# A change to a kernel

A Trainium2 kernel in raw Bass. Each change is traced through the code before it is run; then its result is given, and at the end why.

## The inputs

From the reference program:

~~~python
kernel_name = 'mk_prb_d1_jaxref_r4_4993da'
_drawn_inputs = setup_inputs
def setup_inputs(seed: int=0):
    np.random.seed(seed)
    _w = jnp.asarray
    def _L0_attn_setup():
        import jax, jax.numpy as jnp
        import numpy as np
        EMBED_DIM = 256
        NUM_HEADS = 16
        HEAD_DIM = EMBED_DIM // NUM_HEADS
        LN_EPS = 1e-05
        def _layernorm(x, g, b):
            mu = jnp.mean(x, axis=-1, keepdims=True)
            var = jnp.mean(jnp.square(x - mu), axis=-1, keepdims=True)
            return (x - mu) * jax.lax.rsqrt(var + LN_EPS) * g + b
        key = jax.random.key(seed)
        ks = jax.random.split(key, 5)
        N, L, C = (32, 577, EMBED_DIM)
        x = jax.random.normal(ks[0], (N, L, C), dtype=jnp.float32)
        ln1_g = jnp.ones((C,), dtype=jnp.float32)
        ln1_b = jnp.zeros((C,), dtype=jnp.float32)
        w_in = jax.random.normal(ks[1], (3 * C, C), dtype=jnp.float32) * C ** (-0.5)
        b_in = jax.random.normal(ks[2], (3 * C,), dtype=jnp.float32) * 0.02
        w_out = jax.random.normal(ks[3], (C, C), dtype=jnp.float32) * C ** (-0.5)
        b_out = jax.random.normal(ks[4], (C,), dtype=jnp.float32) * 0.02
        return {'x': x, 'ln1_g': ln1_g, 'ln1_b': ln1_b, 'w_in': w_in, 'b_in': b_in, 'w_out': w_out, 'b_out': b_out}
    _L0_attn_in = _L0_attn_setup()
    def _L0_ffn_setup():
        import jax, jax.numpy as jnp
        import numpy as np
        EMB = 256
        FF = 4 * EMB
        def _ternary(w):
            scale = jnp.maximum(jnp.mean(jnp.abs(w)), 1e-08)
            w_t = jnp.clip(jnp.round(w / scale), -1.0, 1.0)
            return w + jax.lax.stop_gradient(w_t - w)
        key = jax.random.key(seed)
        kx, k1, k2, kb1, kb2 = jax.random.split(key, 5)
        x = jax.random.normal(kx, (4, 512, EMB), dtype=jnp.float32)
        lim1 = 1.0 / np.sqrt(EMB)
        lim2 = 1.0 / np.sqrt(FF)
        W1 = jax.random.uniform(k1, (FF, EMB), jnp.float32, -lim1, lim1)
        b1 = jax.random.uniform(kb1, (FF,), jnp.float32, -lim1, lim1)
        W2 = jax.random.uniform(k2, (EMB, FF), jnp.float32, -lim2, lim2)
        b2 = jax.random.uniform(kb2, (EMB,), jnp.float32, -lim2, lim2)
        return {'x': x, 'W1': W1, 'b1': b1, 'W2': W2, 'b2': b2}
    _L0_ffn_in = _L0_ffn_setup()
    _d = {'L0_attn_x': _L0_attn_in['x'], 'L0_attn_ln1_g': _L0_attn_in['ln1_g'], 'L0_attn_ln1_b': _L0_attn_in['ln1_b'], 'L0_attn_w_in': _L0_attn_in['w_in'], 'L0_attn_b_in': _L0_attn_in['b_in'], 'L0_attn_w_out': _L0_attn_in['w_out'], 'L0_attn_b_out': _L0_attn_in['b_out'], 'L0_ffn_W1': _L0_ffn_in['W1'], 'L0_ffn_b1': _L0_ffn_in['b1'], 'L0_ffn_W2': _L0_ffn_in['W2'], 'L0_ffn_b2': _L0_ffn_in['b2']}
    _x0 = _d['L0_attn_x']
    _d['L0_attn_x'] = jax.random.normal(jax.random.fold_in(jax.random.key(seed), 1), (2, 2048, 256), dtype=_x0.dtype)
    del _x0
    return _d
def setup_inputs(seed=0):
    import zlib
    import numpy as np
    out = dict(_drawn_inputs(seed))
    spreads = {'L0_attn_ln1_g': (1.0, 0.6), 'L0_attn_ln1_b': (0.0, 0.8)}
    factors = {'L0_attn_w_in': 8.0,
     'L0_attn_b_in': 8.0,
     'L0_attn_w_out': 8.0,
     'L0_attn_b_out': 64.0,
     'L0_ffn_b1': 25.32,
     'L0_ffn_b2': 64.0}
    for name, (base, spread) in spreads.items():
        noise = np.random.default_rng([zlib.crc32(name.encode()), seed]).standard_normal(out[name].shape)
        drawn = base * np.exp(spread * noise) if base else spread * noise
        out[name] = jnp.asarray(drawn.astype(out[name].dtype))
    for name, factor in factors.items():
        out[name] = (out[name] * factor).astype(out[name].dtype)
    return out
~~~

## The kernel

This version passes the check below. Parts that the changes do not touch are left out, as marked.

~~~python
from contextlib import ExitStack
import concourse.bass as bass
from concourse import mybir
F32 = mybir.dt.float32
F16 = mybir.dt.float16
I32 = mybir.dt.int32
ALU = mybir.AluOpType
ACT = mybir.ActivationFunctionType
AX = mybir.AxisListType
ds = bass.ds
P = 128
EPS = 1e-5
BANK = 512
ROT = 3
ROWS = 48
KROWS = 50
TILE = 64
TOP = 2.0 ** 12
SHIFT = 2.0 ** 15
EXPONENT = 0x7F800000
XS = 256.0
HTOP = 2.0 ** 14
AHEAD = 2
STEPS = 4
WARM = 16
PERIOD = "BBAPBBAPBBAPBBAP"
def wait(eng, sem, value):
    if not isinstance(value, int) or value > 0:
        eng.wait_ge(sem, value)
def attention_ffn(nc, x, cols, rows, w_qv, w_o, w_1, w_2, ident, out):
    NB, L, C = x.shape
    FF = w_1.shape[1] // (C // P)
    D = 16
    H = C // D
    NH = NB * H
    KC = C // P
    KF = FF // P
    NBLK = L // P
    NCH = L // BANK
    TG = BANK // P
    NT = NB * L // P
    NG = NT // TG
    HC = P // D
    NPER = NBLK // 2
    NA = NBLK * (NCH // 2)
    NE = NBLK * NCH
    W = 2 * BANK
    HALF = BANK // 2
    SCALE = 1.0 / float(D) ** 0.5
    assert NCH == 4 and NB == 2 and NH > 2 * ROT
    x_v = x.rearrange("b (g p t) c -> (b g) p t c", t=TG, p=P)
    out_v = out.rearrange("b (g p t) c -> (b g) p t c", t=TG, p=P)
    q_dram = nc.dram_tensor("q_parts", (2, C, NB * L), F16, kind="Internal").ap()
    o_dram = nc.dram_tensor("o_heads", (NH, NCH, 2 * D, BANK), F32, kind="Internal").ap()
    f_dram = nc.dram_tensor("norm_factors", (NG, BANK), F32, kind="Internal").ap()
    r_dram = nc.dram_tensor("o_recip", (NH, NCH, BANK), F32, kind="Internal").ap()
    ctx = ExitStack()
    with ctx:
        def sb(name, shape, dt=F32):
            return ctx.enter_context(nc.sbuf_tensor(name, shape, dt))
        def sem(name):
            return ctx.enter_context(nc.semaphore(name))
# ... lines 63 to 68 left out
        w1 = sb("w1", [P, KC * FF])
        w2 = sb("w2", [P, KF * C])
        w1t = sb("w1_ternary", [P, KC, FF], F16)
        w2t = sb("w2_ternary", [P, KF, C], F16)
        idf = sb("ident_f32", [P, P])
        idh = sb("ident_f16", [P, P], F16)
        ones = sb("ones", [P, P])
        col = sb("columns", [P, 3 * KC + KF])
        g_col, b_col, bq_col = (col[:, n * KC:(n + 1) * KC] for n in range(3))
        b1_col = col[:, 3 * KC:3 * KC + KF]
        row = sb("rows", [P, 4, C])
        bq_row, bv_row, bo_row, b2_row = (row[:, n, :] for n in range(4))
        bias_row = sb("bias_row", [P, C])
        wabs = sb("wabs", [P, 2])
        b1abs = sb("b1_abs", [P, KF + 1])
        thr = sb("thr", [P, 2])
        half = sb("half", [P, 2])
# ... lines 86 to 135 left out
        qp = sb("q_split", [P, KC, 2, BANK], F16)
        hid = sb("hidden", [P, KF, BANK])
        below = below_sb[:, :, :].rearrange("p i n -> p (i n)")
        scratch = [scr[:, n, :].rearrange("p (k c) -> p k c", k=KC) for n in range(4)]
        absq, absv, wqs, wvs = scratch
        wos, abso = absq, absv
        hp = [w[:, :].bitcast(F16).rearrange("p (f n) -> p f n", f=KF) for w in (w1, w2)]
        resid = sb("resid", [P, NT, C])
        v_all = sb("v_all", [P, NT, C])
# ... lines 145 to 155 left out
        def flat(t):
            return t[:, :, :].rearrange("p a b -> p (a b)")
        def f32(t, n):
            return flat(t).bitcast(F32)[:, n * BANK:(n + 1) * BANK]
# ... lines 160 to 165 left out
        NTILE = NT0 + NCH
        HR = P - D
        o_tile = [below_sb[:, n, :] for n in range(4)]
        r_tile = [scr[:, n, :] for n in range(4)]
        o_rest = [flat(t)[0:HR, n * BANK:(n + 1) * BANK] for t in (xn, qt) for n in range(2)]
        r_rest = [f32(t, n)[0:HR, :] for t in (w1t, w2t) for n in range(2)]
        on = [hid[:, n, :].bitcast(F16).rearrange("p (s n) -> p s n", s=2) for n in range(NT0)] + [x1, x2] + on_k
        on_rest = [scr[0:HR, n, :].bitcast(F16).rearrange("p (s n) -> p s n", s=2) for n in range(NCH)]
        o_last = [qp[:, k, :, :].rearrange("p s n -> p (s n)").bitcast(F32) for k in range(2)]
        def o_parts(g, k):
            if g < NCH:
                return on[KC * g + k]
            return on_rest[g - NCH] if k else on[NT0 + g - NCH]
        ps = ctx.enter_context(nc.psum_tensor("ps", [P, 8 * BANK], F32))
        def bank(b, n=1):
            return ps[:, b * BANK:(b + n) * BANK]
        tr_x = [bank(0), bank(1)]
        pq = [bank(4), bank(5)]
        pf = [bank(6), bank(7)]
        bound_q, bound_v, b_wv = pq[0][:, 0:C], pq[0][:, C:2 * C], pq[1][:, 0:C]
        total = [pf[0][:, 0:1], tr_x[0][:, 0:1]]
        bound_o = tr_x[1][:, 0:C]
        b_wq, sum_b1 = pq[1][:, C:C + KC], pq[1][:, C + KC:C + KC + 1]
# ... lines 189 to 192 left out
        py = [bank(2), bank(3)]
# ... lines 194 to 231 left out
        s_h = sem("hidden_psum")
        s_g = sem("gelu_done")
        s_h1 = sem("hidden_part1")
        s_h2 = sem("hidden_part2")
        s_f = sem("ffn_psum")
        s_ra = sem("resid_ffn_added")
        s_ld = [sem(f"head_loaded{i}") for i in range(ROT)]
# ... lines 239 to 272 left out
        BETWEEN = (1, 3, 5)
        EARLY = 6
        def tile(c):
            return TILE * (c % 2)
        def a_step(eng, h, v, a):
            pair = pa[a % 2]
            wait(eng, s_r, NA * h + a - 1)
            blk = a // 2
            for j in range(2):
                c = 2 * (a % 2) + j
                r = tile(c)
                mm = eng.matmul(pair[:, j * BANK:(j + 1) * BANK], key[v][r:r + ROWS, blk * P:(blk + 1) * P],
                                qry[v][r:r + ROWS, c * BANK:(c + 1) * BANK], start=True, stop=True)
            mm.then_inc(s_a, 1)
        MAX_AT = 56
        EVAC_AT = 3
        TURNS = NE + 1
        assert ROT * TURNS % len(pb) == 0
        def ring_bank(k, i, last):
            return pb[(TURNS * k + i + (i >= MAX_AT and not last)) % len(pb)]
        def max_bank(k):
            return pb[(TURNS * ((k + ROT - 1) % ROT) + MAX_AT) % len(pb)][:, 0:P // 2].bitcast(F16)
        def max_transpose(eng, h, k):
            eng.wait_ge(s_mp, 2 * h + 2)
            wait(eng, s_e, NE * (h - 1) + MAX_AT - len(pb) + 1)
            eng.transpose(max_bank(k)[0:2 * NBLK, 0:P], max_split[:, :, :].rearrange("p s k -> p (s k)"), idh[:, :]).then_inc(s_mt, 1)
        def pv_half(eng, h, kb, x):
            whole = kb in (0, NBLK - 1)
            if whole and x == 0:
                return
            if x == 0 or whole:
# ... lines 304 to 306 left out
                if kb == 0:
                    wait(eng, s_o, h)
            c0, c1 = (0, BANK) if whole else (x * HALF, (x + 1) * HALF)
            for c in range(NCH):
                mm = eng.matmul(pv[32 * c:32 * c + 2 * D, c0:c1], vst[:, kb, :],
                                prob[kb % 2][:, c * BANK + c0:c * BANK + c1], start=(kb == 0), stop=(kb == NBLK - 1))
            if x:
                mm.then_inc(s_pv, 1)
        def b_chunk(eng, h, v, kb, c):
            i = NCH * kb + c
# ... lines 317 to 320 left out
            elif MAX_AT <= i < MAX_AT + len(pb) - 1:
                eng.wait_ge(s_e, NE * h + i - len(pb) + 2)
            else:
                wait(eng, s_e, NE * h + i - len(pb) + 1)
            r = tile(c)
            eng.matmul(ring_bank(v, i, False), key[v][r:r + KROWS, kb * P:(kb + 1) * P],
                       qry[v][r:r + KROWS, c * BANK:(c + 1) * BANK], start=True, stop=True).then_inc(s_b, 1)
        def pe_head(eng, j, k):
            h = j * ROT + k
            first = h == 0
            left = NH - 1 - h
            i, kb, x = 0, -1, 0
            for q in range(NPER):
                steps = iter([(1 if q + AHEAD < NPER else 2, STEPS * ((q + AHEAD) % NPER) + n) for n in range(STEPS)])
                for what in PERIOD:
                    if what == "B":
# ... lines 337 to 340 left out
                    elif what == "P":
                        if kb >= 0:
                            pv_half(eng, h, kb, x)
                        elif not first:
                            pv_half(eng, h - 1, NBLK - 1, x)
                        kb, x = kb + x, 1 - x
                    else:
                        ahead, a = next(steps)
                        if left >= ahead:
# ... lines 350 to 352 left out
        def last_at(n):
            return [m for m in range(NBLK) if min(m // TG * TG + TG + 1 + m % TG, NBLK) == n]
        def last_chunk(eng, i):
            h, v = NH - 1, (NH - 1) % ROT
            kb, c = i % NBLK, i // NBLK
            if i == 0:
                eng.wait_ge(s_mr, 32 * (h + 1))
            eng.wait_ge(s_e, NE * h + i - len(pb) + 1)
            r = tile(i)
            eng.matmul(ring_bank(v, i, True), key[v][r:r + KROWS, kb * P:(kb + 1) * P],
                       qry[v][r:r + KROWS, c * BANK:(c + 1) * BANK], start=True, stop=True).then_inc(s_b, 1)
        def pv_block(eng, n):
            h, c, k0 = NH - 1, n // TG, n % TG * NCH
            eng.wait_ge(s_e, NE * h + NCH * (n + 1))
            if n == 0 or n == 2:
                eng.wait_ge(s_vs, 2 * h + 1 + n // 2)
            if k0 == 0:
                eng.wait_ge(s_o, h + max(0, c - 1))
            for j in range(NCH):
                mm = eng.matmul(pv_last[c % 2][32 * j:32 * j + 2 * D, :], vst[:, k0 + j, :],
                                prob[n % 2][:, j * BANK:(j + 1) * BANK], start=(k0 == 0), stop=(k0 == NBLK - NCH))
            mm.then_inc(s_pv, 1)
        def project(eng, n, j):
            g, t = n // 2, 2 * (n % 2) + j
            if j == 0:
                if n == 0:
                    eng.wait_ge(s_op, 1)
                if g < NCH:
                    eng.wait_ge(s_on, 3 * KC * (g + 1))
                else:
                    eng.wait_ge(s_on, 3 * (NT0 + g - NCH + 1))
                    eng.wait_ge(s_kn, g - NCH + 1)
                wait(eng, s_yd, n - 1)
            terms = [(k, a, b) for k in range(KC) for a, b in ((0, 0), (1, 0), (0, 1))]
            for m, (k, a, b) in enumerate(terms):
                rows = HR if g >= NCH and k else P
                mm = eng.matmul(py[n % 2][:, j * C:(j + 1) * C], o_parts(g, k)[0:rows, a, t * P:(t + 1) * P],
                                wop[0:rows, b, k, :], start=(m == 0), stop=(m == len(terms) - 1))
            if j:
                mm.then_inc(s_y, 1)
        def project_last(eng, m):
            c, t = m // TG, m % TG
            eng.wait_ge(s_o, NH + c)
            if m < 3 * TG:
                wait(eng, s_ld2, m)
            eng.matmul(pl[m][:, 0:C + 1], o_last[c % 2][:, t * P:(t + 1) * P], wl[:, :], start=True, stop=True).then_inc(s_yl, 1)
        def pe_last(eng):
            eng.wait_ge(s_r, NA * NH)
            eng.wait_ge(s_wl, 16 * 2 * NCH)
            for n in range(NBLK):
                for j in range(2):
                    last_chunk(eng, NCH * n + j)
                if n:
                    pv_block(eng, n - 1)
                else:
                    pv_half(eng, NH - 2, NBLK - 1, 1)
                for j in range(2, NCH):
# ... lines 410 to 417 left out
        NPC = 4
        block = ctx.enter_context(nc.Block())
        @block.sync
        def _(sp):
            def load_x(g):
                sp.dma_start(resid[:, g * TG:(g + 1) * TG, :], x_v[g]).then_inc(s_x[g], 16)
# ... lines 424 to 428 left out
            def store_factors(g):
                sp.wait_ge(s_fc, 2 * (g + 1))
                sp.dma_start(f_dram[g].rearrange("(t p) -> p t", p=P), f_col[:, g % 2, :], allow_slow_non_contiguous=True).then_inc(s_fs, 16)
            def load_factors(g):
                sp.wait_ge(s_fs, 16 * (g + 1))
                wait(sp, s_qf, KC * g)
                sp.dma_start(f_row[:, :], f_dram[g:g + 1, :].to_broadcast((P, BANK))).then_inc(s_fl, 16)
# ... lines 436 to 451 left out
            def store_q(g):
                if g + 1 < NG:
                    load_factors(g + 1)
                sp.wait_ge(s_q2, KC * (g + 1))
                for k in range(KC):
                    sp.dma_start(q_dram[:, k * P:(k + 1) * P, g * BANK:(g + 1) * BANK].rearrange("s p n -> p s n"),
                                 qp[:, k, :, :]).then_inc(s_qs, 16)
                if g + 2 < NG:
                    store_factors(g + 2)
            def load_head(h, v):
                b, hh = h // H, h % H
                src = q_dram[:, ds(hh * D, D), ds(b * L, L)]
                for r in (0, TILE):
                    sp.dma_start(key[v][r:r + 2 * D, :], src).then_inc(s_ld[v], 16)
                    sp.dma_start(key[v][r + 2 * D:r + 3 * D, :], src[0]).then_inc(s_ld[v], 16)
                    sp.dma_start(qry[v][r:r + 2 * D, :], src[0:1].to_broadcast((2, D, L))).then_inc(s_ld[v], 16)
                    sp.dma_start(qry[v][r + 2 * D:r + 3 * D, :], src[1]).then_inc(s_ld[v], 16)
            def max_rows_in(h, v):
                sp.wait_ge(s_mc, h + 1)
                for r in (0, TILE):
                    sp.dma_start(qry[v][r + ROWS:r + KROWS, :].rearrange("s (k p) -> s k p", p=P), max_rows[:, :]).then_inc(s_mr, 16)
            def store_o(h):
                sp.wait_ge(s_o, h + 1)
                sp.dma_start(o_dram[h].rearrange("c r n -> (c r) n"), o_sb[:, :]).then_inc(s_os, 16)
# ... lines 476 to 486 left out
            def sums_in(n):
                h0, h1 = pieces[n]
                sp.wait_ge(s_os, 16 * h1)
                sp.dma_start(sums[n], o_dram[h0:h1, :, D, :].rearrange("h c n -> (h c) n")).then_inc(s_sl, 16)
            def recip_out(n):
                h0, h1 = pieces[n]
                sp.wait_ge(s_rc, n + 1)
                sp.dma_start(r_dram[h0:h1].rearrange("h c n -> (h c) n"), rsum[n]).then_inc(s_rw, 16)
            def load_pair(j):
                sp.wait_ge(s_rw, 16 if KC * j < NT0 else 32)
                wait(sp, s_on, 3 * 2 * (j - 1))
                for n in range(2 * j, 2 * j + 2):
                    h0, c = (n % KC * HC, n // KC) if n < NT0 else (H, n - NT0)
                    sp.dma_start(o_tile[n % 4], o_dram[h0:h0 + HC, c, 0:D, :]).then_inc(s_ol[j % 2], 16)
                    sp.dma_start(r_tile[n % 4],
                                 r_dram[h0:h0 + HC, c:c + 1, :].to_broadcast((HC, D, BANK))).then_inc(s_ol[j % 2], 16)
            def load_rest(j, t, src):
                sp.dma_start(t, src).then_inc(s_kl[j], 16)
            PIECE_AT = {H + 1: 0, H + HC + 1: 1}
            PAIR_AT = {H + 4 + j: j for j in range(NT0 // 2)}
# ... lines 507 to 528 left out
            for g in range(NG):
                rows = [(0, TG)] if g + 1 < NG else [(t, t + 1) for t in range(TG)]
                sp.wait_ge(s_yd, 2 * (g + 1))
                for t0, t1 in rows:
                    wait(sp, s_ld2, TG * (g - NCH) + t1 if g >= NCH else 0)
                    sp.dma_start(out_v[g][:, t0:t1, :], resid[:, g * TG + t0:g * TG + t1, :]).then_inc(s_out, 16)
            sp.wait_ge(s_out, 16 * (NG - 1 + TG))
        @block.gpsimd
        def _(pool):
            sets = [(expo[:, :, :], -0.5), (vst[:, :, :], 1.0), (unit[:, :], 1.0 / SHIFT),
                    (key[0][TILE // 2:TILE, :], SHIFT)]
            for n, (dst, value) in enumerate(sets):
                pool.memset(dst, value).then_inc(s_pc, 1)
                pool.wait_ge(s_pc, n + 1)
            pool.memset(wl[:, :], 0.0).then_inc(s_wz, 1)
            def rsqrt(g):
                pool.wait_ge(s_ln, 4 * g + 3)
                pool.tensor_tensor(rstd[:, :, :], veps[:, :, :], expo[:, :, :], ALU.pow).then_inc(s_rs, 1)
            rsqrt(0)
            pool.wait_ge(s_row, 16)
            pool.tensor_tensor(bias_row[:, :], bo_row, b2_row, ALU.add).then_inc(s_row, 1)
            for g in range(1, NG):
                rsqrt(g)
            def add_bias(g):
                pool.wait_ge(s_ra, 2 * (g + 1))
                for t in range(g * TG, (g + 1) * TG):
                    last = pool.tensor_tensor(resid[:, t, :], resid[:, t, :], bias_row[:, :], ALU.add)
                last.then_inc(s_xb, 1)
            def stage(h, n):
                b, hh = h // H, h % H
                k0 = n * NBLK // 2
                pool.tensor_copy(vst[:, k0:k0 + NBLK // 2, 0:D],
                                 v_all[:, ds(b * NBLK + k0, NBLK // 2), ds(hh * D, D)]).then_inc(s_vs, 1)
            def split_max(h):
                pool.wait_ge(s_m, h + 1)
                wait(pool, s_mt, h)
                pool.tensor_tensor(max_split[:, 0, :], neg_max[:, :], unit[:, :], ALU.mult)
                pool.tensor_tensor(max_rest[:, :], neg_max[:, :], unit[:, :], ALU.mult).then_inc(s_mp, 1)
                pool.wait_ge(s_mp, 2 * h + 1)
                pool.tensor_tensor(max_split[:, 1, :], max_rest[:, :], max_split[:, 0, :], ALU.subtract).then_inc(s_mp, 1)
            pool.wait_ge(s_vd, 2 * NG // NB)
            stage(0, 0)
            stage(0, 1)
            split_max(0)
            pool.wait_ge(s_row, 17)
            for g in range(NG):
                add_bias(g)
            pool.wait_ge(s_vd, 2 * NG)
            def normalise(j):
                pool.wait_ge(s_ol[j % 2], 64 * (j // 2 + 1))
                for n in range(2 * j, 2 * j + 2):
                    o = o_tile[n % 4]
                    pool.tensor_tensor(o, o, r_tile[n % 4], ALU.mult).then_inc(s_on, 1)
                    pool.wait_ge(s_on, 3 * n + 1)
                    pool.tensor_copy(on[n][:, 0, :], o).then_inc(s_on, 1)
                    pool.wait_ge(s_on, 3 * n + 2)
                    pool.tensor_tensor(on[n][:, 1, :], o, on[n][:, 0, :], ALU.subtract).then_inc(s_on, 1)
            PAIR_AT = {H + 5 + j: j for j in range(NT0 // 2)}
            PAIR_AT.update({H + HC + 5 + j: NT0 // 2 + j for j in range((NTILE - NT0) // 2)})
            for h in range(1, NH):
                pool.wait_ge(s_pv, NBLK * h - NBLK // 2)
                stage(h, 0)
                split_max(h)
                pool.wait_ge(s_pv, NBLK * h)
                stage(h, 1)
                if h in PAIR_AT:
                    normalise(PAIR_AT[h])
        @block.vector
        def _(dve):
            dve.memset(ones[:, :], 1.0).then_inc(s_c, 1)
            def ternary(j, src, dst):
# ... lines 600 to 603 left out
                dve.wait_ge(s_wd, n + 1)
                dve.tensor_scalar(half[:, j:j + 1], thr[:, j:j + 1], 0.5, None, ALU.mult)
                dve.tensor_scalar(nhalf[:, j:j + 1], thr[:, j:j + 1], -0.5, None, ALU.mult).then_inc(s_wd, 1)
                dve.wait_ge(s_wd, n + 2)
                dve.tensor_scalar(below, src[:, :], nhalf[:, j:j + 1], None, ALU.is_lt).then_inc(s_wd, 1)
                dve.wait_ge(s_wd, n + 3)
                dve.scalar_tensor_tensor(out=dst[:, :, :].rearrange("p k n -> p (k n)"), in0=src[:, :],
                                         scalar=half[:, j:j + 1], in1=below, op0=ALU.is_gt,
                                         op1=ALU.subtract).then_inc(s_wd, 1)
            def stats_of(g):
# ... lines 614 to 624 left out
                wait(dve, s_rs, g)
                dve.tensor_scalar(veps[:, 0, :], mv[:, :, 1], EPS, None, ALU.add)
                dve.tensor_scalar(veps[:, 1, :], mv[:, :, 1], 1.0 + EPS, EPS * EPS, ALU.mult, ALU.add).then_inc(s_ln, 1)
            def norm(g):
# ... lines 629 to 640 left out
            def second_parts(g):
                dve.wait_ge(s_tr, g + 1)
                for k in range(KC):
                    dve.wait_ge(s_x1, KC * g + k + 1)
                    dve.scalar_tensor_tensor(out=x2[:, k, :], in0=tr_x[k], scalar=XS, in1=x1[:, k, :],
                                             op0=ALU.mult, op1=ALU.subtract).then_inc(s_x2, 1)
            def q_split(g):
                dve.wait_ge(s_fl, 16 * (g + 1))
                for k in range(KC):
                    dve.wait_ge(s_q, KC * g + k + 1)
                    dve.tensor_tensor(qt[:, k, :], pq[k], f_row[:, :], ALU.mult).then_inc(s_qf, 1)
                wait(dve, s_qs, 16 * KC * g)
                for k in range(KC):
                    dve.wait_ge(s_qa, KC * g + k + 1)
                    dve.scalar_tensor_tensor(out=qp[:, k, 1, :], in0=qt[:, k, :], scalar=sbq_col[:, k:k + 1], in1=qp[:, k, 0, :],
                                             op0=ALU.add, op1=ALU.subtract).then_inc(s_q2, 1)
            def value(g, j):
                dve.wait_ge(s_v, 2 * g + j + 1)
                for t in range(2):
                    last = dve.scalar_tensor_tensor(out=v_all[:, g * TG + 2 * j + t, :], in0=pq[j][:, t * C:(t + 1) * C],
                                                    scalar=f_col[:, g % 2, 2 * j + t:2 * j + t + 1], in1=bvs[:, :],
                                                    op0=ALU.mult, op1=ALU.add)
                last.then_inc(s_vd, 1)
            def add_ffn(g, j):
                r = resid[:, g * TG + 2 * j:g * TG + 2 * j + 2, :]
                dve.wait_ge(s_f, 2 * g + j + 1)
                dve.scalar_tensor_tensor(out=r, in0=pf[j].rearrange("p (t c) -> p t c", c=C), scalar=hu[:, 0:1], in1=r,
                                         op0=ALU.mult, op1=ALU.add).then_inc(s_ra, 1)
            def reach_of_q():
                dve.wait_ge(s_abs, 1)
                dve.tensor_tensor(reach[:, :], gabs[:, :], babs[:, :], ALU.add).then_inc(s_sg, 1)
                dve.wait_ge(s_sg, 1)
                for k in range(KC):
                    dve.tensor_scalar(b_rep[:, k, :], ones[:, :], b_col[:, k:k + 1], None, ALU.mult)
                    last = dve.tensor_scalar(reach_rep[:, k, :], ones[:, :], reach[:, k:k + 1], None, ALU.mult)
                last.then_inc(s_sg, 1)
            def sigma():
# ... lines 678 to 682 left out
                dve.tensor_reduce(bound[:, 0:1], bound_row[:, :], AX.X, ALU.max)
                dve.tensor_scalar(bound[:, 1:2], sum_b1, float(C), None, ALU.add)
                dve.tensor_reduce(bound[:, 2:3], vbound_row[:, :], AX.X, ALU.max).then_inc(s_sg, 1)
                dve.wait_ge(s_sg, 4)
# ... lines 687 to 689 left out
                dve.wait_ge(s_sg, 5)
                dve.tensor_scalar(floor2[:, :].bitcast(I32), bound[:, :].bitcast(I32), EXPONENT, None,
                                  ALU.bitwise_and).then_inc(s_sg, 1)
                dve.wait_ge(s_sg, 6)
                dve.reciprocal(inv2[:, :], floor2[:, :])
                dve.tensor_scalar(hu[:, :], floor2[:, 1:2], 1.0 / HTOP, None, ALU.mult)
                dve.tensor_scalar(vun[:, :], floor2[:, 2:3], 1.0 / HTOP, None, ALU.mult)
                dve.tensor_scalar(unsig[:, :], floor2[:, 0:1], 1.0 / TOP, None, ALU.mult).then_inc(s_sg, 1)
                dve.wait_ge(s_sg, 7)
                dve.tensor_scalar(gq_col[:, :], g_col, inv2[:, 0:1], TOP, ALU.mult, ALU.mult)
                dve.tensor_scalar(gv_col[:, :], g_col, inv2[:, 2:3], HTOP, ALU.mult, ALU.mult)
                dve.tensor_scalar(sbq_col[:, :], bqe_col[:, :], inv2[:, 0:1], TOP, ALU.mult, ALU.mult)
                dve.tensor_scalar(hs[:, :], inv2[:, 1:2], HTOP, None, ALU.mult)
                dve.tensor_scalar(vsc[:, :], inv2[:, 2:3], HTOP, None, ALU.mult)
                dve.tensor_scalar(esc[:, :], unsig[:, :], unsig[:, 0:1], SCALE, ALU.mult, ALU.mult).then_inc(s_sg, 1)
                dve.wait_ge(s_sg, 8)
                dve.tensor_scalar(bvs[:, :], bv_sum[:, :], vsc[:, 0:1], None, ALU.mult).then_inc(s_sg, 1)
            def out_scale():
                dve.wait_ge(s_ob, 1)
                dve.tensor_reduce(obound[:, :], bound_o, AX.X, ALU.max).then_inc(s_od, 1)
                dve.wait_ge(s_od, 1)
                dve.tensor_scalar(obound[:, :], obound[:, :], 2.0 ** -40, 2.0 ** 60, ALU.max, ALU.min).then_inc(s_od, 1)
                dve.wait_ge(s_od, 2)
                dve.tensor_scalar(ofloor[:, :].bitcast(I32), obound[:, :].bitcast(I32), EXPONENT, None,
                                  ALU.bitwise_and).then_inc(s_od, 1)
                dve.wait_ge(s_od, 3)
                dve.reciprocal(oinv[:, :], ofloor[:, :])
                dve.tensor_scalar(yun[:, :], ofloor[:, :], vun[:, 0:1], 1.0 / HTOP, ALU.mult, ALU.mult).then_inc(s_od, 1)
                dve.wait_ge(s_od, 4)
                dve.tensor_scalar(osc[:, :], oinv[:, :], HTOP, None, ALU.mult).then_inc(s_od, 1)
            def results(g, rows=None):
                for i in range(KF // 2):
                    if rows and i:
                        rows(2 if g == NG - 1 else 1)
                    if i == KF // 2 - 1:
                        value(g, 0)
                    dve.wait_ge(s_h1, KF // 2 * g + i + 1)
                    if g == 0 and i == 0:
                        dve.wait_ge(s_wd, 8)
                    dve.scalar_tensor_tensor(out=hp[1][:, 2 * i:2 * i + 2, :], in0=hid[:, 2 * i:2 * i + 2, :],
                                             scalar=hs[:, 0:1], in1=hp[0][:, 2 * i:2 * i + 2, :],
                                             op0=ALU.mult, op1=ALU.subtract).then_inc(s_h2, 1)
            def max_step(h, a):
                if a == 0:
                    wait(dve, s_m, h)
                dve.wait_ge(s_a, NA * h + a + 1)
                dve.tensor_reduce(part_max[:, a // 2, a % 2:a % 2 + 1], pa[a % 2], AX.X, ALU.max).then_inc(s_r, 1)
            def split_max(h):
                dve.wait_ge(s_r, NA * (h + 1))
                wait(dve, s_mp, 2 * h)
                dve.tensor_reduce(neg_max[:, :], part_max[:, :, :], AX.X, ALU.max, negate=True).then_inc(s_m, 1)
            stats_of(0)
            reach_of_q()
            norm(0)
            sigma()
            second_parts(0)
            dve.wait_ge(s_wqs, KC + 1)
            dve.tensor_tensor(wqp[:, 1, :, :], wqs, wqp[:, 0, :, :], ALU.subtract).then_inc(s_wqp, 1)
            ternary(0, w1, w1t)
            stats_of(1)
            dve.wait_ge(s_wvs, KC + 1)
            dve.tensor_tensor(wvp[:, 1, :, :], wvs, wvp[:, 0, :, :], ALU.subtract).then_inc(s_wvp, 1)
            q_split(0)
            norm(1)
            dve.wait_ge(s_id, 16)
            dve.tensor_copy(idh[:, :], idf[:, :]).then_inc(s_idh, 1)
            ternary(1, w2, w2t)
            out_scale()
            results(0)
            steps = iter([(0, a) for a in range(NA)] + [(1, a) for a in range(2)])
            def first_rows(n):
                for _ in range(n):
                    max_step(*next(steps))
            for g in range(1, NG - 1):
                second_parts(g)
                stats_of(g + 1)
                value(g - 1, 1)
                if g == 1:
                    dve.wait_ge(s_ow, KC + 1)
                    dve.tensor_tensor(wop[:, 1, :, :], wos, wop[:, 0, :, :], ALU.subtract).then_inc(s_op, 1)
                norm(g + 1)
                for j in range(2):
                    add_ffn(g - 1, j)
                q_split(g)
                results(g, first_rows if g >= NG // NB else None)
            g = NG - 1
            second_parts(g)
            value(g - 1, 1)
            add_ffn(g - 1, 0)
            first_rows(EARLY)
            add_ffn(g - 1, 1)
            q_split(g)
            results(g, first_rows)
            value(g, 1)
            first = EARLY + 2 * (KF // 2 - 1) + (NG - 1 - NG // NB) * len(BETWEEN)
            first_rows(TG * KF // 4)
            add_ffn(g, 0)
            first_rows(NA - first - TG * KF // 4)
            split_max(0)
            first_rows(2)
            add_ffn(g, 1)
            def recip(n):
                dve.wait_ge(s_sl, 16 * (n + 1))
                dve.reciprocal(rsum[n], sums[n]).then_inc(s_rc, 1)
            for h in range(1, NH):
                for a in range(2 if h == 1 else 0, NA):
                    max_step(h, a)
                split_max(h)
                if h in (H + 3, H + HC + 3):
                    recip(0 if h < H + HC else 1)
            def add_y(n, lasts):
                r = resid[:, 2 * n:2 * n + 2, :]
                dve.wait_ge(s_y, n + 1)
                dve.wait_ge(s_xb, n // 2 + 1)
                wait(dve, s_ld2, lasts)
                dve.scalar_tensor_tensor(out=r, in0=py[n % 2].rearrange("p (t c) -> p t c", c=C), scalar=yun[:, 0:1], in1=r,
                                         op0=ALU.mult, op1=ALU.add).then_inc(s_yd, 1)
            def normalise_rest(j):
                o = o_rest[j]
                dve.wait_ge(s_kl[j], 32)
                dve.wait_ge(s_on, 3 * NTILE)
                dve.tensor_tensor(o, o, r_rest[j], ALU.mult).then_inc(s_kp, 1)
                dve.wait_ge(s_kp, 2 * j + 1)
                dve.tensor_copy(on_rest[j][:, 0, :], o).then_inc(s_kp, 1)
                dve.wait_ge(s_kp, 2 * j + 2)
                dve.tensor_tensor(on_rest[j][:, 1, :], o, on_rest[j][:, 0, :], ALU.subtract).then_inc(s_kn, 1)
            def add_last(m, adds):
                dve.wait_ge(s_yl, m + 1)
                dve.reciprocal(r_last[:, m:m + 1], pl[m][:, C:C + 1]).then_inc(s_lr, 1)
                dve.wait_ge(s_lr, m + 1)
                dve.wait_ge(s_yd, adds)
                r = resid[:, NT // NB + m, :]
                dve.scalar_tensor_tensor(out=r, in0=pl[m][:, 0:C], scalar=r_last[:, m:m + 1], in1=r,
                                         op0=ALU.mult, op1=ALU.add).then_inc(s_ld2, 1)
            lasts = 0
            for n in range(NBLK):
                add_y(n, lasts)
                if n == 0:
                    recip(2)
                if NCH <= n < 2 * NCH:
                    normalise_rest(n - NCH)
                for m in last_at(n):
                    add_last(m, n + 1)
                    lasts += 1
            for m in last_at(NBLK):
                add_last(m, NBLK)
        @block.scalar
        def _(act):
            act.dma_start(idf[:, :], ident).then_inc(s_id, 16)
            act.dma_start(col[:, :], cols).then_inc(s_col, 16)
            act.dma_start(w1[:, :], w_1).then_inc(s_w[0], 16)
            act.dma_start(row[:, :, :].rearrange("p n c -> p (n c)"), rows.to_broadcast((P, 4 * C))).then_inc(s_row, 16)
            act.wait_ge(s_c, 1)
            act.activation(ready[:, :], ones[:, 0:1], ACT.Gelu)
            def abs_sum(j, w):
                act.wait_ge(s_w[j], 16)
                act.activation(hid[:, KF // 2 * j:KF // 2 * (j + 1), :].rearrange("p f n -> p (f n)"), w[:, :], ACT.Abs,
                               accum_out=wabs[:, j:j + 1]).then_inc(s_wa, 1)
            act.wait_ge(s_col, 16)
            act.activation(gabs[:, :], g_col, ACT.Abs, scale=float(C) ** 0.5)
            act.activation(babs[:, :], b_col, ACT.Abs)
            act.activation(b1abs[:, 0:KF], b1_col, ACT.Abs, accum_out=b1abs[:, KF:KF + 1]).then_inc(s_abs, 1)
            act.wait_ge(s_wqv, 16)
            act.activation(absq, wq, ACT.Abs)
            act.activation(absv, wv, ACT.Abs).then_inc(s_abs, 1)
            act.wait_ge(s_row, 16)
            act.activation(bv_abs[:, :], bv_row, ACT.Abs)
            act.activation(bq_abs[:, :], bq_row, ACT.Abs).then_inc(s_abs, 1)
            abs_sum(0, w1)
            def scaled(w, col, out, part, s):
                for k in range(KC):
                    act.activation(out[:, k, :], w[:, k, :], ACT.Identity, scale=col[:, k:k + 1]).then_inc(s, 1)
                act.wait_ge(s, KC)
                act.activation(part[:, 0, :, :], out, ACT.Copy).then_inc(s, 1)
            def group(g, first):
                act.wait_ge(s_tr, g + 1)
                wait(act, s_h, KF * g)
                wait(act, s_v, 2 * g)
                for k in range(KC):
                    act.activation(x1[:, k, :], tr_x[k], ACT.Copy, scale=XS).then_inc(s_x1, 1)
                if first:
                    act.wait_ge(s_sg, 8)
                    scaled(wq, gq_col, wqs, wqp, s_wqs)
                    scaled(wv, gv_col, wvs, wvp, s_wvs)
                    abs_sum(1, w2)
                    act.wait_ge(s_wo, 16)
                    act.activation(abso, wo[:, :, :], ACT.Abs).then_inc(s_oa, 1)
                else:
                    if g == 1:
                        act.wait_ge(s_od, 5)
                        for k in range(KC):
                            act.activation(wos[:, k, :], wo[:, k, :], ACT.Identity, scale=osc[:, 0:1]).then_inc(s_ow, 1)
                        act.wait_ge(s_ow, KC)
                        act.activation(wop[:, 0, :, :], wos, ACT.Copy).then_inc(s_ow, 1)
                    act.wait_ge(s_q2, KC * g)
                    act.wait_ge(s_qs, 16 * KC * g)
                for k in range(KC):
                    act.wait_ge(s_qf, KC * g + k + 1)
                    act.activation(qp[:, k, 0, :], qt[:, k, :], ACT.Identity, bias=sbq_col[:, k:k + 1]).then_inc(s_qa, 1)
                wait(act, s_h2, KF // 2 * g)
                for f in range(KF):
                    act.wait_ge(s_h, KF * g + f + 1)
                    act.activation(hid[:, f, :], pf[f % 2], ACT.Gelu, scale=1.0 / XS, bias=b1_col[:, f:f + 1]).then_inc(s_g, 1)
                    if f % 2:
                        if first and f == 1:
                            act.wait_ge(s_wd, 4)
                        act.wait_ge(s_g, KF * g + f + 1)
                        act.activation(hp[0][:, f - 1:f + 1, :], hid[:, f - 1:f + 1, :], ACT.Identity,
                                       scale=hs[:, 0:1]).then_inc(s_h1, 1)
            group(0, True)
            for g in range(1, NG):
                group(g, False)
            def evacuate(h):
                act.wait_ge(s_pv, NBLK * (h + 1))
                wait(act, s_os, 16 * h)
                act.activation(o_sb[:, :], pv, ACT.Copy).then_inc(s_o, 1)
            def copy_max(h, k):
                act.wait_ge(s_mt, h + 1)
                wait(act, s_mr, 32 * h)
                act.activation(max_rows[:, :], max_bank(k)[0:2 * NBLK, 0:P], ACT.Copy).then_inc(s_mc, 1)
            def evacuate_last(c):
                act.wait_ge(s_pv, NBLK * (NH - 1) + TG * (c + 1))
                wait(act, s_yl, TG * (c - 1))
                act.activation(o_last[c % 2], pv_last[c % 2], ACT.Copy).then_inc(s_o, 1)
            def head(h, k, first=False, last=False):
                for i in range(NE):
                    kb, c = i // NCH, i % NCH
                    act.wait_ge(s_b, NE * h + i + 1)
                    if c == 0 and not (first and kb < 2):
                        act.wait_ge(s_pv, NBLK * h + kb - 1)
                    act.activation(prob[kb % 2][:, c * BANK:(c + 1) * BANK], ring_bank(k, i, last), ACT.Exp,
                                   scale=exp_scale).then_inc(s_e, 1)
                    if i == EVAC_AT and not first:
                        evacuate(h - 1)
                    if i == MAX_AT - 1 and not last:
                        copy_max(h + 1, (k + 1) % ROT)
                    if last and c == NCH - 1 and kb % TG == 0 and kb:
                        evacuate_last(kb // TG - 1)
            exp_scale = act.alloc_register("exp_scale")
            act.reg_load(exp_scale, esc[0:1, 0:1].bitcast(I32))
            copy_max(0, 0)
            head(0, 0, first=True)
            for h in range(1, NH):
                head(h, h % ROT, last=h == NH - 1)
            evacuate_last(TG - 1)
        @block.tensor
        def _(pe):
            def ffn_down(g, t, between=None):
                for f in range(KF):
                    for i in range(2):
                        mm = pe.matmul(pf[t // 2][:, (t % 2) * C:(t % 2 + 1) * C], hp[i][:, f, t * P:(t + 1) * P],
                                       w2t[:, f, :], start=(f == 0 and i == 0), stop=(f == KF - 1 and i == 1))
                    if f == KF - 1 and t % 2:
                        mm.then_inc(s_f, 1)
                    if between and f % 2:
                        between()
            def abs_total(j):
                pe.wait_ge(s_wa, j + 1)
                pe.matmul(total[j], ones[:, :], wabs[:, j:j + 1], start=True, stop=True).then_inc(s_wp, 1)
            def part_products(out, rows, cols, n):
                terms = [(k, i, j) for k in range(KC) for i, j in ((0, 0), (0, 1), (1, 0))]
                for m, (k, i, j) in enumerate(terms):
                    mm = pe.matmul(out, rows(k, i, j), cols(k, i, j), start=(m == 0), stop=(m == len(terms) - 1))
                return mm
            xp = (x1, x2)
            def values(g, j):
                if g == 0:
                    pe.wait_ge(s_wvp, 1)
                pe.wait_ge(s_qf, KC * g + j + 1)
                for t in range(2 * j, 2 * j + 2):
                    mm = part_products(pq[j][:, (t % 2) * C:(t % 2 + 1) * C],
                                       lambda k, i, n: xp[n][:, k, t * P:(t + 1) * P],
                                       lambda k, i, n: wvp[:, i, k, :], C)
                mm.then_inc(s_v, 1)
            def group(g, between=None, between_down=None):
                pe.wait_ge(s_ln, 4 * g + 4)
                wait(pe, s_x2, KC * g)
                if g == 1:
                    pe.wait_ge(s_wd, 5)
                    pe.wait_ge(s_od, 1)
                wait(pe, s_r, max(0, g - NG // NB) * len(BETWEEN))
                for k in range(KC):
                    for t in range(TG):
                        mm = pe.transpose(tr_x[k][:, t * P:(t + 1) * P], xn[:, t, k * P:(k + 1) * P], idf[:, :])
                mm.then_inc(s_tr, 1)
                first = g == 0
                if first:
                    abs_total(0)
                    pe.wait_ge(s_wqp, 1)
                    pe.wait_ge(s_sg, 9)
                else:
                    values(g - 1, 1)
                    pe.wait_ge(s_h2, KF // 2 * g)
                    for t in range(TG):
                        ffn_down(g - 1, t, between_down if t >= TG // 2 else None)
                wait(pe, s_vd, 2 * g)
                pe.wait_ge(s_x2, KC * (g + 1))
                for o in range(KC):
                    mm = part_products(pq[o], lambda k, i, n: wqp[:, i, k, o * P:(o + 1) * P],
                                       lambda k, i, n: xp[n][:, k, :], BANK)
                    mm.then_inc(s_q, 1)
                if first:
                    pe.wait_ge(s_wd, 4)
                for f in range(KF):
                    if f < 2:
                        wait(pe, s_ra, 2 * (g - 1) + f + 1)
                    else:
                        pe.wait_ge(s_g, KF * g + f - 1)
                    for k in range(KC):
                        for i, part in enumerate(xp):
                            mm = pe.matmul(pf[f % 2], w1t[:, k, f * P:(f + 1) * P], part[:, k, :],
                                           start=(k == 0 and i == 0), stop=(k == KC - 1 and i == 1))
                    mm.then_inc(s_h, 1)
                    if first and f == 1:
                        abs_total(1)
                        pe.wait_ge(s_oa, 1)
                        for k in range(KC):
                            mm = pe.matmul(bound_o, ones[:, :], abso[:, k, :], start=(k == 0), stop=(k == KC - 1))
                        mm.then_inc(s_ob, 1)
                    if f == 3:
                        values(g, 0)
                    if between and (f in BETWEEN or (g == NG - 1 and f > 1)):
                        between()
            pe.wait_ge(s_c, 1)
            for n in range(WARM):
                pe.matmul(pf[1][:, 0:P], ones[:, :], ones[:, :], start=True, stop=True)
            pe.wait_ge(s_abs, 2)
            pe.wait_ge(s_sg, 2)
            for out, rows, cols in ((bound_q, reach_rep, absq), (bound_v, reach_rep, absv), (b_wv, b_rep, wv)):
                for k in range(KC):
                    pe.matmul(out, rows[:, k, :], cols[:, k, :], start=(k == 0), stop=(k == KC - 1))
            for o in range(KC):
                for k in range(KC):
                    pe.matmul(b_wq[:, o:o + 1], wq[:, k, o * P:(o + 1) * P], b_col[:, k:k + 1], start=(k == 0), stop=(k == KC - 1))
            pe.matmul(sum_b1, ones[:, :], b1abs[:, KF:KF + 1], start=True, stop=True).then_inc(s_qb, 1)
            pe.wait_ge(s_id, 16)
            group(0)
            steps = iter([(0, a) for a in range(NA)] + [(1, a) for a in range(2)])
            def first_a():
                h, a = next(steps, (None, None))
                if h is None:
                    return
                if a == 0:
                    pe.wait_ge(s_ld[h], 128)
                a_step(pe, h, h, a)
            def first_a_early(calls=iter(range(TG * KF // 4))):
                n = next(calls)
                if n == 0:
                    pe.wait_ge(s_x2, KC * NG)
                if n < EARLY:
                    first_a()
            for g in range(1, NG - 1):
                if g == NG // NB:
                    pe.wait_ge(s_pad, 16 * (2 * ROT - 1))
                group(g, first_a if g >= NG // NB else None)
            group(NG - 1, first_a, first_a_early)
            values(NG - 1, 1)
            pe.wait_ge(s_h2, KF // 2 * NG)
            for t in range(TG):
                ffn_down(NG - 1, t, first_a)
            pe.wait_ge(s_idh, 1)
            pe.wait_ge(s_vd, 2 * NG)
            max_transpose(pe, 0, 0)
            for a in range(2, STEPS * AHEAD):
                a_step(pe, 1, 1, a)
            pe.wait_ge(s_ra, 2 * NG)
            pe_head(pe, 0, 0)
            for h in range(1, NH - 1):
                pe_head(pe, h // ROT, h % ROT)
            pe_last(pe)
def kernel(L0_attn_x, L0_attn_ln1_g, L0_attn_ln1_b, L0_attn_w_in, L0_attn_b_in, L0_attn_w_out, L0_attn_b_out,
           L0_ffn_W1, L0_ffn_b1, L0_ffn_W2, L0_ffn_b2):
    import numpy as np
    import concourse.bacc as bacc
    from concourse.bass_utils import run_bass_kernel_spmd
    c = L0_attn_x.shape[2]
    def array(a):
        return np.ascontiguousarray(np.asarray(a))
    def columns(v):
        return array(np.asarray(v).reshape(-1, P).T)
    w_in, b_in = np.asarray(L0_attn_w_in), np.asarray(L0_attn_b_in)
    def by_rows(w):
        return array(np.asarray(w).T.reshape(-1, P, w.shape[0]).transpose(1, 0, 2).reshape(P, -1))
    arrays = {
        "x": array(L0_attn_x),
        "cols": array(np.concatenate([columns(L0_attn_ln1_g), columns(L0_attn_ln1_b), columns(b_in[0:c]), columns(L0_ffn_b1)], axis=1)),
        "rows": array(np.concatenate([b_in[0:c], b_in[2 * c:3 * c], np.asarray(L0_attn_b_out), np.asarray(L0_ffn_b2)])[None, :]),
        "w_qv": array(np.concatenate([by_rows(w_in[0:c]), by_rows(w_in[2 * c:3 * c])], axis=1)), "w_o": by_rows(np.asarray(L0_attn_w_out)),
        "w_1": by_rows(np.asarray(L0_ffn_W1)), "w_2": by_rows(np.asarray(L0_ffn_W2)),
        "ident": np.eye(P, dtype=np.float32),
    }
    nc = bacc.Bacc("TRN2", target_bir_lowering=False, num_devices=1)
    args = [nc.dram_tensor(f"in_{n}", a.shape, mybir.dt.from_np(a.dtype), kind="ExternalInput").ap()
            for n, a in arrays.items()]
    out = nc.dram_tensor("out", tuple(L0_attn_x.shape), F32, kind="ExternalOutput").ap()
    attention_ffn(nc, *args, out)
    r = run_bass_kernel_spmd(nc, [{f"in_{n}": a for n, a in arrays.items()}], core_ids=[0])
    return r.results[0]["out"]
~~~

## The check

Each version is built for the chip and then run in the instruction-level simulator with its race detector on. The run must end, and the outputs must be finite and agree with the reference within bounds. A version can fail by a data race, a semaphore race, a deadlock, NaN or inf, wrong values, a read of memory that it has not written, or a refusal by the build. The simulator fills memory that was never written with NaN and refuses most reads of bytes that still belong to an earlier tile.

## Change 1, to the kernel above

~~~diff
--- before.py
+++ after.py
@@ -775,18 +775,19 @@
             g = NG - 1
             second_parts(g)
             value(g - 1, 1)
+            first_rows(KF // 2)
             add_ffn(g - 1, 0)
-            first_rows(EARLY)
+            first_rows(EARLY - KF // 2)
             add_ffn(g - 1, 1)
             q_split(g)
             results(g, first_rows)
             value(g, 1)
             first = EARLY + 2 * (KF // 2 - 1) + (NG - 1 - NG // NB) * len(BETWEEN)
-            first_rows(TG * KF // 4)
+            first_rows(NA - first)
+            split_max(0)
+            first_rows(1)
             add_ffn(g, 0)
-            first_rows(NA - first - TG * KF // 4)
-            split_max(0)
-            first_rows(2)
+            first_rows(1)
             add_ffn(g, 1)
             def recip(n):
                 dve.wait_ge(s_sl, 16 * (n + 1))
@@ -934,15 +935,18 @@
             evacuate_last(TG - 1)
         @block.tensor
         def _(pe):
-            def ffn_down(g, t, between=None):
+            def ffn_down(g, tiles, between=None):
                 for f in range(KF):
-                    for i in range(2):
-                        mm = pe.matmul(pf[t // 2][:, (t % 2) * C:(t % 2 + 1) * C], hp[i][:, f, t * P:(t + 1) * P],
-                                       w2t[:, f, :], start=(f == 0 and i == 0), stop=(f == KF - 1 and i == 1))
-                    if f == KF - 1 and t % 2:
-                        mm.then_inc(s_f, 1)
-                    if between and f % 2:
-                        between()
+                    if 0 in tiles and f % 2 == 0:
+                        pe.wait_ge(s_h2, KF // 2 * g + f // 2 + 1)
+                    for t in tiles:
+                        for i in range(2):
+                            mm = pe.matmul(pf[t // 2][:, (t % 2) * C:(t % 2 + 1) * C], hp[i][:, f, t * P:(t + 1) * P],
+                                           w2t[:, f, :], start=(f == 0 and i == 0), stop=(f == KF - 1 and i == 1))
+                        if f == KF - 1 and t % 2:
+                            mm.then_inc(s_f, 1)
+                        if between and f % 2:
+                            between()
             def abs_total(j):
                 pe.wait_ge(s_wa, j + 1)
                 pe.matmul(total[j], ones[:, :], wabs[:, j:j + 1], start=True, stop=True).then_inc(s_wp, 1)
@@ -979,9 +983,9 @@
                     pe.wait_ge(s_sg, 9)
                 else:
                     values(g - 1, 1)
-                    pe.wait_ge(s_h2, KF // 2 * g)
-                    for t in range(TG):
-                        ffn_down(g - 1, t, between_down if t >= TG // 2 else None)
+                    ffn_down(g - 1, (0, 2))
+                    ffn_down(g - 1, (1,), between_down)
+                    ffn_down(g - 1, (3,), between_down)
                 wait(pe, s_vd, 2 * g)
                 pe.wait_ge(s_x2, KC * (g + 1))
                 for o in range(KC):
@@ -1044,9 +1048,8 @@
                 group(g, first_a if g >= NG // NB else None)
             group(NG - 1, first_a, first_a_early)
             values(NG - 1, 1)
-            pe.wait_ge(s_h2, KF // 2 * NG)
-            for t in range(TG):
-                ffn_down(NG - 1, t, first_a)
+            for tiles in ((0, 2), (1,), (3,)):
+                ffn_down(NG - 1, tiles, first_a)
             pe.wait_ge(s_idh, 1)
             pe.wait_ge(s_vd, 2 * NG)
             max_transpose(pe, 0, 0)
~~~

### Trace

1. The hunks in order.
 - DVE tail: `first_rows(KF // 2)` now precedes `add_ffn(g - 1, 0)`, and `EARLY - KF // 2` rows follow it. After `value(g, 1)`, all remaining rows of head 0 and `split_max(0)` come before `add_ffn(g, 0)`. This touches `s_r`, `s_m`, `s_f`, `pa`, `pf` and `part_max`.
 - `ffn_down` takes a tuple of tiles, loops f outside t, and waits on `s_h2` per pair of f when tile 0 is in the tuple. It touches `pf[0]` (bank 6), `pf[1]` (bank 7), `hp`, `w2t`, `s_f` and `s_h2`.
 - PE `group`: the wait `s_h2 >= KF // 2 * g` is removed and the calls become (0,2), (1,), (3,).
 - PE tail: the same, with `first_a` as `between`, and the wait `s_h2 >= KF // 2 * NG` removed.

 Constants: KC=2, KF=8, TG=4, NG=8, NA=32, C=256.

2. DVE order in group 7. PE has issued 3 rows in each of groups 4, 5 and 6, so steps 0..8 precede. In `group(7)`, (0,2) has no `between`. (1,) calls `first_a_early` at f=1,3,5,7, which gives steps 9..12. (3,) makes four more calls, of which two are real: steps 13, 14. The iterator holds 8 calls and 8 are made. DVE reduces 9..12, then waits `s_f >= 13`. In (1,) the `s_f` increment at f=7 is issued before `between()`, and step 12 needs only `s_r >= 11`. Steps 13, 14 then match `first_rows(2)`, and `add_ffn(6, 1)` waits `s_f >= 14`. No cycle.

3. Last tail. After `group(7)`, whose f loop calls `between` at f=1..7, PE has issued 9+6+7 = 22 steps (0..21). DVE has taken 9+6+6 = 21 by the end of `results(7)`, which is `first`. DVE then takes 11 more to reach 32, `split_max(0)` waits `s_r >= 32`, then comes step 32. PE's (0,2) calls `first_a` for two tiles at four odd f, giving steps 22..29. (1,) gives 30..33. Step 32 waits `s_r >= 31`. At f=7 the `s_f` increment is issued before step 33, which waits `s_r >= 32`. Every value is reachable without `add_ffn(7, 0)`, so there is no deadlock. `max_step(1, 0)` waits `s_m >= 1`, which the preceding `split_max(0)` gives.

4. Count of `s_f`. The increment fires on `f == KF - 1 and t % 2`: t=0 and 2 give none, t=1 and t=3 one each. Two per group, with bank 6 finished at the first and bank 7 at the second, as `add_ffn(g, j)` expects. At t=1 all of tiles 0 and 1 are complete.

5. Accumulation groups. In (0,2), tile 0 accumulates in bank 6 and tile 2 in bank 7, interleaved. The Trainium skill's PSUM page says that a first matmul clears bits over its own 2 KiB bank only, so two open groups in different banks do not disturb each other. Tile 1 starts in bank 6 after tile 0 has stopped, and tile 3 in bank 7 after tile 2. Values are safe here.

6. Are the operands ready per pair? At even f the wait is `s_h2 >= 4*g' + f//2 + 1`. For g'=0, f=0 it is 1; f=2, 2; f=6, 4. `results` writes `hp[1][:, 2i:2i+2]` with increment i+1, after `s_h1`, which covers `hp[0][:, 2i:2i+2]`. So f=0,1 read pair 0 only, and both halves are covered. `w2t` for g'=0: DVE waits `s_wd >= 8` before its first `s_h2` increment, so the weights are complete. Tiles 1 and 3 follow (0,2), which has already waited for 4g'+4. Inputs close.

7. What else did the removed wait cover? `s_h2 >= 4g` meant that all four pairs were through, hence `s_h1` for pair 3, hence gelu f=6 and f=7, which read `pf[f % 2]`: bank 6 and bank 7. Those are the banks that `ffn_down` overwrites. The reader is `act.activation(hid[:, f, :], pf[f % 2], ACT.Gelu, ...)`, incrementing `s_g`.

 Does another wait cover those two reads before the first down matmul? Take g=2, whose down call is for g'=1.
 - The f loop of `group(1)` waits `s_g >= KF*1 + f - 1`; at f=7 that is 14, meaning gelu f=0..5 of group 1. Gelu 6 and 7 make it 15 and 16.
 - `group(2)` waits `s_ln >= 12`. DVE calls `norm(2)` in its g=1 iteration, before `q_split(1)`. Lines of `norm` are left out. ACT's gelus of group 1 come after its wait `s_qf >= 3`, which `q_split(1)` supplies, so `norm(2)` cannot itself wait for gelu 6 or 7 without a cycle.
 - `s_x2 >= 4` comes from `second_parts(1)`, earlier still.
 - `s_r` waits for 0 at g=2.
 - `values(1, 1)` waits `s_qf >= 4`, also before the gelus.
 - `ffn_down(1, (0, 2))` at f=0 waits `s_h2 >= 5`: pair 0, reached after gelu f=0 and f=1 of group 1.

 So the tile 0 matmul with `start=True` writes bank 6 with only gelu 0..5 known complete, while gelu 6 may still read bank 6. Tile 2, f=0 likewise writes bank 7 against gelu 7. The later waits (`s_h2 >= 6`, 7, 8) come after those first writes. Only the last, at f=6, would order the gelus.

8. Later groups. For g=5, `s_r >= 3` is met by the row taken at i=3 of `results(4)`, which follows pair 2, again gelu 5. For the tail, step 21 waits `s_r >= 20`, met inside the two rows before pair 3's `s_h1` wait; `values(7, 1)` adds `s_qf >= 16`. Neither reaches gelu 6 or 7. The gap therefore recurs at every down call traced, the final one included.

9. Could timing hide it? Between the f=7 hidden matmuls and the down projection, PE has eight transposes and twelve value matmuls, so ACT may often be through. That is not an ordering: ACT and PE are separate queues, and the semaphore value PE waits on does not imply the read. The Trainium skill's PSUM page also warns that a TensorE write and a ScalarE read in one bank × quadrant at once raise a collision error.

10. Hidden matmuls of the next group against `add_ffn`: they still wait `s_ra >= 2*(g-1)+f+1` for f<2, so banks 6 and 7 are drained. ACT's rewrite of `hp[0]` for group g waits on `s_h` increments that PE issues after the down matmuls, and matmuls complete in program order. Both close.

11. Weighing. Counts, deadlock, accumulation and operand readiness close. The one fault is the unordered write of `pf[0]` and `pf[1]` by the first down matmuls against the gelu reads of f=6 and f=7, missing by structure on every schedule and met early in the run. If timing kept them apart the values would be right, so the expected report is a data race on PSUM.

Verdict before the run: it fails with a data race (chance of passing: 7 in 100).

### Result

The version failed with a data race.

~~~text
PsumBankConflict: PSUM bank conflict (core 0): PE WRITE(ps) and the earlier Activation READ(ps) both use PSUM bank 6, partitions 0-31, and nothing orders them: the earlier instruction is Activation instruction #35 and engine PE is only synchronized with Activation instructions through #33.
Prior Instruction I-4066 : ACT Activation wait:S[hidden_psum]>=7 out=[dt.float32@hidden_set+3072:[[4096, 128], [1, 512]]] in=[dt.float32@ps_set+3072:[[4096, 128], [1, 512]], dt.float32@columns_set+12:[[14, 128], [1, 1]], 0.00390625, 0] func=ActivationFunctionType.Gelu  update:S[gelu_done]++1
Current Instruction I-9276 :  PE Matmult wait:S[hidden_part2]>=1 out=[dt.float32@ps_set+3072:[[4096, 128], [1, 256]]] in=[dt.float16@w2_ternary_set:[[2048, 128], [1, 256]], dt.float16@w1_set:[[4096, 128], [1, 128]]] start_tensor_calc=True stop_tensor_calc=False tile_size=(128, 128) tile_position=(0, 0) 
~~~

## Trying a fix

Steps 7 and 8 already found this fault. The PE matmult waiting `hidden_part2` >= 1 is group 0's first down matmul into bank 6. Activation #35, waiting `hidden_psum` >= 7, is gelu f=6, which reads it; PE is synchronized with Activation only through #33. Bank 7 has the same gap with f=7.

~~~diff
--- before.py
+++ after.py
@@ -941,4 +941,6 @@
                         pe.wait_ge(s_h2, KF // 2 * g + f // 2 + 1)
                     for t in tiles:
+                        if f == 0 and t % 2 == 0:
+                            pe.wait_ge(s_g, KF * g + KF - 1 + t // 2)
                         for i in range(2):
                             mm = pe.matmul(pf[t // 2][:, (t % 2) * C:(t % 2 + 1) * C], hp[i][:, f, t * P:(t + 1) * P],
~~~

Tile 0 now waits for `s_g` 8g+7 and tile 2 for 8g+8, the gelus f=6 and f=7 that last read banks 6 and 7. Their hidden matmuls are issued already and neither gelu needs a down product of its own group, so no cycle forms. Tiles 1 and 3 follow in queue order. The remaining risk is that `split_max(0)` now precedes `add_ffn(g, 0)`: `max_transpose` could meet that read if the left-out `pb` puts its bank at 6, which its `s_vd` wait makes unlikely. Chance of passing: 88 in 100.

The patched version passed the check.

The pass confirms the order for banks 6 and 7 in the simulator; the patched version was not run on a chip. It cures the fault with two waits, one for each bank's last gelu. The per-pair `s_h2` waits stay, but only tile 0's two matmuls at f=0 can still overlap gelu 7. The forecast's doubt about `split_max(0)` rested on the left-out `pb`; no race showed there. The `s_vd` wait that it names orders nothing after `add_ffn(7, 0)`: it is met by `value(7, 1)`, which DVE runs earlier, so it is at most a hint at which bank the transpose uses. No hunk was tested alone.

## Why change 1 failed

In the kernel before the change, `pe.wait_ge(s_h2, KF // 2 * g)` stood ahead of each down projection (`KF // 2 * NG` at the tail) and ordered both banks' last gelus. The per-pair waits protect the operands but not the destination.

The deciding rule comes from the message and the Trainium skill's PSUM page: accesses by two engines to one bank × quadrant must be ordered. On a chip an overlap raises a collision error and the reader mostly gets wrong data; a matmul landing earlier destroys hidden values not yet read.

The trace in hindsight. Step 7 decided it: it followed the removed wait to the two gelu reads. It worked the case g=2; the message shows the same gap one group earlier, at group 0.

Step 9 is false for the last call: "between the f=7 hidden matmuls and the down projection, PE has eight transposes and twelve value matmuls" holds inside `group`. At the tail there are no transposes, only step 21 and the twelve value matmuls.

Step 7's reading of `norm` and step 6's `s_wd >= 8` rest partly on left-out lines. The failing run settles the open order for bank 6. Bank 7 with gelu 7 follows from the printed code but is not named by the message, and no run tested its wait in the patched version alone.

To carry over. When one full-count wait before a PSUM accumulation is split into per-chunk operand waits, list what the full count also implied about other engines' earlier accesses to the destination banks, and check that each of them is still ordered before the first matmul that writes its bank.
